# Two transformer layers: relative-position attention, then causal attention with gated experts

A Trainium2 kernel in raw Bass, and a series of changes to it. Each change is traced through the code, then its result is given.

For each of eight images the kernel runs layer 0 (attention over 1024 tokens, six heads in three pairs, with relative-position rows) and layer 1 (causal attention, then four gated experts). SP moves data and spills operands to DRAM scratch. PE fills the PSUM score slots and ACT turns them into exponentials. Pool splits operands into levels while DVE does norms, residuals and maxima. All five programs sit in one `Block` and are ordered by semaphores. Those in `INCS` start at `START` = 2, and `upto` computes their counts per image and stage; the few for the set-up, such as `ones_set`, start at 0. In layer 0 each pair's score operand lies in one of two slots of `qs_raw`; its height rows hold one quarter per half `c` and are replaced midway through the pair, counted by `turn_in`.

## The inputs

The reference program's inputs, by name, type and shape:

~~~text
x: float32 [8, 32, 32, 96]
L0_conv_qkv_w: float32 [96, 288]
L0_conv_qkv_b: float32 [288]
L0_conv_proj_w: float32 [96, 96]
L0_conv_proj_b: float32 [96]
L0_conv_rel_pos_h: float32 [63, 16]
L0_conv_rel_pos_w: float32 [63, 16]
L1_attn_w_attn: float32 [96, 288]
L1_attn_w_proj: float32 [96, 96]
L1_ffn_gate_w: float32 [96, 4]
L1_ffn_gate_b: float32 [4]
L1_ffn_w1: float32 [4, 96, 384]
L1_ffn_b1: float32 [4, 384]
L1_ffn_w2: float32 [4, 384, 96]
L1_ffn_b2: float32 [4, 96]
~~~

## The kernel

This version passes the check below. Parts that the changes do not touch are left out, as marked.

~~~python
from contextlib import ExitStack
import concourse.bass as bass
from concourse import mybir
F32 = mybir.dt.float32
F32R = mybir.dt.float32r
BF16 = mybir.dt.bfloat16
ALU = mybir.AluOpType
ACT = mybir.ActivationFunctionType
AX = mybir.AxisListType.X
B, HS, WS, C = 8, 32, 32, 96
T = HS * WS
NH, HD = 6, 16
P = 128
NT = T // P
HALF = 512
NC = T // HALF
PAIRS = NH // 2
NE, HID = 4, 384
HJ = HID // P
GROUP = C // 32
SCALE = HD ** -0.5
BIG = 1.0e30
WIN = 2 * HS - 1
QUARTERS, QROWS = 4, HS // 4
W_HI, MAX_ROW, W_LO, H_HI, H_LO, QK_ROWS = 0, HS - 1, HS, 2 * HS, 2 * HS + QROWS, 2 * HS + 2 * QROWS
S_PARTS = ((0, 2), (0, 3), (1, 2))
R_H_LO, R_W_LO, R_H_HI, R_W_HI = 0, HS, 2 * HS, 3 * HS
PAIR_LOADS = 16 * (2 * (4 + 3) + 3)
GN_EPS, LN_EPS, GATE_EPS = 1e-5, 1e-5, 1e-9
REL_STEP = 4
REL_FILLS = HS // (2 * REL_STEP)
ATT_FILLS = NH * NT
Q_SLOTS = (0, 0, 1, 1, 0, 2)
K_SLOTS = (0, 1, 0, 1, 2, 0)
C_ID, C_GRP, C_TIE, C_S1, C_S2, C_END = 0, 128, 224, 240, 241, 242
STAGES = ("p_gn", "p_qkv0", "gn", "attn1", "p_rel", "lead", "turn", "last_turn", "attn0", "qkv0", "attn0b", "norm", "mix")
LEAD = 6
QKV_AT = 2 * NT + 2
def max_cols(layer, t, kc):
    return max(0, min(HALF, (t + 1) * P - kc * HALF)) if layer else HALF
def max_steps(layer, heads):
    return [(h, t, kc) for h in heads for t in range(NT) for kc in range(NC) if max_cols(layer, t, kc)]
MAX_STEPS = {"attn0": max_steps(0, range(2, NH)), "attn1": max_steps(1, range(2, NH)), "lead": max_steps(0, range(2))}
PER_PAIR = [len(MAX_STEPS[s]) // (PAIRS - 1) for s in ("attn0", "attn1")]
LEAD_EARLY = 8
MAXES = [("max", i) for i in range(2 * NT)]
def seq(text):
    names = {"u": "up", "d": "down", "b": "back", "m": "max", "R": "rel", "H": "rhi", "L": "rlo", "v": "val0", "V": "val", "q": "qk"}
    return [(names.get(w.rstrip("0123456789"), w.rstrip("0123456789")), int(w.lstrip("abcdefghijklmnopqrstuvwxyzRHLV") or 0))
            for w in text.split()]
MIX = seq("gate gates u0 u1 R0 d0 H0 L0 H1 L1 v0 u2 d1 v1 ln den R1 u3 d2 u4 H2 L2 u5 res H3 d3 nrm L3 u6 d4 d5 tr R2 H4 L4 q0 q1 lev V0 "
# ... lines 52 to 62 left out
def parts(kind):
    return [p for p in ("rel", "a", "next_mix") if there(p, kind)]
def part_of(what):
    return "a" if what[0] in ("up", "down", "back", "gate", "gates") else "rel" if what[0] in ("rel", "rhi", "rlo", "val0") else "next_mix"
def steps(stage, kind):
    return [x for x in MIX if part_of(x) in parts(kind)]
def fills(stage, kind):
    return [x for x in steps(stage, kind) if x[0] in ("up", "max", "tmax", "res", "tr", "qk", "val", "val0")]
def by_act(what):
    return what[0] in ("up", "tr", "tmax", "val", "val0")
_ATT = {"attn0": 1, "attn1": 1}
_PROJ = {"norm": 1, "next_mix": 1}
_DEN = {"turn": 1, "next_mix": 1}
_GN = {"p_gn": 1, "gn": 1}
_LEVELS = {"next_mix": 2}
_QKV0 = {"p_qkv0": 2, "qkv0": 2}
_NORMS = {**_GN, **_PROJ}
INCS = {
# ... lines 81 to 116 left out
START = 2
def kind_of(it):
    if it is None:
        return "first"
    return "body" if not isinstance(it, int) else {0: "second", B - 2: "pre", B - 1: "last"}.get(it, "body")
def incs(sem, stage, kind):
    table = INCS[sem]
    if stage == "mix":
        return sum(table.get(p, 0) for p in parts(kind))
    return table.get(stage, 0) if there(stage, kind) else 0
def before(sem, stage, kind):
    return sum(incs(sem, s, kind) for s in STAGES[:STAGES.index(stage)])
def total(sem, kind):
    return before(sem, "mix", kind) + incs(sem, "mix", kind)
PER = {s: total(s, "body") for s in INCS}
def upto(sem, it, stage, n):
    kind = kind_of(it)
    here = START + before(sem, stage, kind) + n
    if it is None:
        return here
    here += total(sem, "first")
    if kind == "second":
        return here
    if kind == "last":
        return here + total(sem, "second") + (B - 3) * PER[sem] + total(sem, "pre")
    return it * PER[sem] + (total(sem, "second") - PER[sem] + here)
def att_t(layer, n):
    return ("attn0b", n - QKV_AT) if layer == 0 and n >= QKV_AT else (f"attn{layer}", n)
def att_m(layer, p):
    return ("attn1", p - 1) if layer else ("attn0", p - 1) if p else ("lead", 0)
def tile_at(layer, t):
    return t % NC * (NT // NC) + t // NC if layer else t
def next_layer0(it):
    return kind_of(it) in ("first", "second", "body")
def next_lead(it):
    return kind_of(it) != "last"
def t_slot(stage, n):
    return n % 2
def s_bank(stage, n):
    return n % 2
def q_from(layer, kt):
    return kt * P if layer else 0
def build(nc, x_tok, x_t, consts, hots, masks, w_qkv0, b_qkv0, w_p0, b_p0, rel_h, rel_w, w_qkv1, w_p1, gate_w, gate_b,
          w1, b1, w2, b2, out):
    with ExitStack() as ctx:
        def sb(name, shape, dt=F32):
            return ctx.enter_context(nc.sbuf_tensor(name, shape, dt))
        def ps(name, shape):
            return ctx.enter_context(nc.psum_tensor(name, shape, F32))
        sems = {n: ctx.enter_context(nc.semaphore(n)) for n in INCS}
# ... lines 167 to 214 left out
        const_in = ctx.enter_context(nc.semaphore("const_in"))
        setup = ctx.enter_context(nc.semaphore("setup"))
        first_in = ctx.enter_context(nc.semaphore("first_in"))
        ones_set = ctx.enter_context(nc.semaphore("ones_set"))
        first_x = ctx.enter_context(nc.semaphore("first_x"))
# ... lines 220 to 282 left out
        scr = nc.dram_tensor("scr", [C, 2, 3, T], BF16).ap()
        scr32 = nc.dram_tensor("scr32", [C, 4, T], F32).ap()
        scr_d = scr.rearrange("(h d) s l t -> d s l h t", d=HD)
        scr1 = nc.dram_tensor("scr1", [C, 2, 3, T], BF16).ap()
        scr1_d = scr1.rearrange("(h d) s l t -> d s l h t", d=HD)
        scr32_d = scr32.rearrange("(h d) s t -> d s h t", d=HD)
        scr_rel = nc.dram_tensor("scr_rel", [P, NH, T], F32).ap()
        loads = [
            (au[0:2 * HS, :], hots), (probs[:, 0, 0:2 * P], masks), (wqkv[1][:, :], w_qkv1),
            (wp[0][0:C, :], w_p0), (wp[0][C:C + 1, :], b_p0), (wp[1][:, :], w_p1), (gw[0:C, :], gate_w),
            (gw[C:C + 1, :], gate_b),
            (w1s[0:C, :].rearrange("c (e h) -> c e h", e=NE), w1.rearrange("e c h -> c e h")),
            (w1s[C:C + 1, :], b1), (w2s[:, :, :], w2.rearrange("e (j p) c -> p (e j) c", p=P)), (b2s[:, :], b2),
            (relf, rel_h), (relf_w, rel_w),
        ]
        w_hots = hots[HS:2 * HS - 1, :]
        loads += [(il[a:a + WS - 1, :], w_hots) for a in (W_HI, W_LO)]
        loads += [(il[a:a + QROWS, n * QROWS * WS:(n + 1) * QROWS * WS], hots[0:QROWS, 0:QROWS * WS])
                  for a in (H_HI, H_LO) for n in range(QUARTERS)]
        first_loads = [(cst[:, :], consts), (wqkv[0][0:C, :], w_qkv0), (wqkv[0][C:C + 1, :], b_qkv0)]
        n_setup, n_ones = 28, 8
        block = ctx.enter_context(nc.Block())
        @block.sync
        def _(sp):
            for sem in sems.values():
                sp.sem_inc(sem, START)
            sp.dma_start(xg[0:C, :], x_t[0]).then_inc(first_x, 16)
            for dst, src in first_loads:
                sp.dma_start(dst, src).then_inc(first_in, 16)
            sp.wait_ge(ones_set, 2)
            for dst, src in loads:
                sp.dma_start(dst, src).then_inc(const_in, 16)
            def fill_slots(dst, src_d, s, slots, heads, done):
                for n, l in enumerate(slots):
                    sp.dma_start(dst[n * HD:(n + 1) * HD, heads, :], src_d[:, s, l, heads]).then_inc(done, 16)
            def gather(it, layer, p):
                sp.wait_ge(o_free, upto("o_free", it, f"attn{layer}", p + 1))
                for hh in range(2):
                    for c in range(NC):
                        h, j = 2 * p + hh, 32 * (2 * hh + c)
                        rows, cols = slice(h * HD, (h + 1) * HD), slice(c * HALF, (c + 1) * HALF)
                        a, b = (j + HD, j) if hh else (j, j + HD)
                        sp.dma_start(au[rows, cols], ot[a:a + HD, p, :]).then_inc(au_in, 16)
                        sp.dma_start(lb[rows, cols], ot[b:b + HD, p, :]).then_inc(au_in, 16)
            def spill_levels(it, st):
                sp.wait_ge(lvl3, upto("lvl3", it, st, 1))
                sp.dma_start(scr[:, 0], split[:, 0]).then_inc(spill_q, 16)
                sp.wait_ge(lvl3, upto("lvl3", it, st, 2))
                sp.dma_start(scr[:, 1, 0:2], split[:, 1, 0:2]).then_inc(spill_k, 16)
                sp.wait_ge(spill_q, upto("spill_q", it, st, 16))
                sp.wait_ge(spill_k, upto("spill_k", it, st, 16))
                fill_slots(qr, scr_d, 0, Q_SLOTS, slice(0, NH), qr_in)
            def spill_wide(it, st):
                sp.wait_ge(wide3, upto("wide3", it, st, 1))
                sp.dma_start(scr32[:, 0], rest_of[0]).then_inc(spill_q, 16)
                sp.dma_start(scr32[:, 1], raw_of[0]).then_inc(spill_q, 16)
                sp.wait_ge(wide3, upto("wide3", it, st, 2))
                sp.dma_start(scr32[:, 2], rest_of[1]).then_inc(spill_k, 16)
                sp.dma_start(scr32[:, 3], raw_of[1]).then_inc(spill_k, 16)
                sp.wait_ge(spill_q, upto("spill_q", it, st, 48))
                sp.wait_ge(spill_k, upto("spill_k", it, st, 48))
            def operands0():
                fill_slots(qa, scr_d, 0, Q_SLOTS[:4], slice(0, NH), ab_in)
                fill_slots(ka, scr_d, 1, K_SLOTS[:4], slice(0, NH), ab_in)
            def quarter(p, c, n, done):
                heads, rows = slice(2 * p, 2 * p + 2), slice(n * QROWS, (n + 1) * QROWS)
                sp.dma_start(qs_raw[H_HI:H_HI + QROWS, p % 2, c], scr_rel[R_H_HI:R_H_HI + HS][rows, heads]).then_inc(done, 16)
                sp.dma_start(qs_raw[H_LO:H_LO + QROWS, p % 2, c], scr_rel[R_H_LO:R_H_LO + HS][rows, heads]).then_inc(done, 16)
            def load_pair(p):
                heads, slot, done = slice(2 * p, 2 * p + 2), p % 2, pair_in[p % 2]
                for c in range(2):
                    sp.dma_start(qs_raw[W_HI:W_HI + WS - 1, slot, c], scr_rel[R_W_HI:R_W_HI + WS - 1, heads]).then_inc(done, 16)
                    sp.dma_start(qs_raw[W_LO:W_LO + WS - 1, slot, c], scr_rel[R_W_LO:R_W_LO + WS - 1, heads]).then_inc(done, 16)
                    quarter(p, c, c, done)
                    for n, (q, _) in enumerate(S_PARTS):
                        a = QK_ROWS + n * HD
                        sp.dma_start(qs_raw[a:a + HD, slot, c], scr32_d[:, q, heads]).then_inc(done, 16)
                for n, (_, k) in enumerate(S_PARTS):
                    a = QK_ROWS + n * HD
                    sp.dma_start(ks_raw[a:a + HD, slot], scr32_d[:, k, heads]).then_inc(done, 16)
            def turn_quarter(it, p, c):
                st, n = att_t(0, (p * NT + 2 * c + 1) * 2 + 1)
                sp.wait_ge(t_full, upto("t_full", it, st, n + 1))
                quarter(p, c, c + 2, turn_in[c])
            def relative(it, st):
                sp.wait_ge(rel_free, upto("rel_free", it, st, incs("rel_free", st, kind_of(it))))
                sp.dma_start(scr_rel[:, 0:3], rel_raw[:, 0:3]).then_inc(spill_rel, 16)
                sp.dma_start(scr_rel[:, 3:NH], rel_raw[:, 3:NH]).then_inc(spill_rel, 16)
            def first_pairs(it, st):
                sp.wait_ge(spill_rel, upto("spill_rel", it, st, 32))
                sp.wait_ge(rel_lead_bf, upto("rel_lead_bf", it, st, NH))
                load_pair(0)
                load_pair(1)
            def slots1(it):
                sp.wait_ge(lvl3, upto("lvl3", it, "mix", 1))
                sp.dma_start(scr1[:, 0], split[:, 0]).then_inc(spill_q, 16)
                sp.wait_ge(lvl3_k1, upto("lvl3_k1", it, "mix", 1))
                sp.dma_start(scr1[:, 1], split[:, 1]).then_inc(spill_k, 16)
                sp.wait_ge(spill_q, upto("spill_q", it, "mix", 16))
                sp.wait_ge(rel_full, upto("rel_full", it, "mix", incs("rel_full", "mix", kind_of(it))))
                fill_slots(qr, scr1_d, 0, Q_SLOTS, slice(0, 2), l1_first)
                sp.wait_ge(spill_k, upto("spill_k", it, "mix", 16))
                fill_slots(kr, scr1_d, 1, K_SLOTS, slice(0, 2), l1_first)
                fill_slots(qr, scr1_d, 0, Q_SLOTS, slice(2, NH), l1_in)
                fill_slots(kr, scr1_d, 1, K_SLOTS, slice(2, NH), l1_in)
            def load_x(row):
                sp.dma_start(xg[0:C, :], x_t[row]).then_inc(xt_in, 16)
            def attention1(it):
                if next_layer0(it):
                    load_x(it + 2)
                if next_lead(it):
                    first_pairs(it - 1 if it else None, "mix")
                for p in range(PAIRS):
                    gather(it, 1, p)
            def attention0(it, row):
                sp.wait_ge(t_free, upto("t_free", it, "attn0", 0))
                sp.dma_start(x0[:, :, :], x_tok[row]).then_inc(x0_in, 16)
                turn_quarter(it, 0, 0)
                turn_quarter(it, 0, 1)
                st, n = att_t(0, 2 * NT - 1)
                sp.wait_ge(t_full, upto("t_full", it, st, n + 1))
                load_pair(2)
                gather(it, 0, 0)
                turn_quarter(it, 1, 0)
                turn_quarter(it, 1, 1)
                if next_layer0(it):
                    spill_levels(it, "qkv0")
                gather(it, 0, 1)
                if next_layer0(it):
                    sp.wait_ge(pair_in[0], upto("pair_a_in", it, "attn0", 2 * PAIR_LOADS))
                    spill_wide(it, "qkv0")
                turn_quarter(it, 2, 0)
                turn_quarter(it, 2, 1)
                if next_layer0(it):
                    operands0()
                gather(it, 0, 2)
                slots1(it)
                if next_layer0(it):
                    relative(it, "mix")
            def store(it, row):
                sp.wait_ge(y_free, upto("y_free", it, "mix", NE))
                sp.dma_start(out[row], x2[:, :, :]).then_inc(out_done, 16)
            sp.wait_ge(ta_free, upto("ta_free", None, "p_qkv0", 2))
            load_x(1)
            spill_levels(None, "p_qkv0")
            spill_wide(None, "p_qkv0")
            operands0()
            relative(None, "p_rel")
            first_pairs(None, "p_rel")
            attention0(None, 0)
            attention1(0)
            attention0(0, 1)
            store(0, 0)
            for it in range(1, B - 2):
                attention1(it)
                attention0(it, it + 1)
                store(it, it)
            attention1(B - 2)
# ... lines 441 to 447 left out
        def _(pe):
            mm = nc.tensor.matmul
            def take_t(it, stage, n):
                pe.wait_ge(t_free, upto("t_free", it, stage, n - 1))
                return psT[:, t_slot(stage, n), :]
# ... lines 453 to 462 left out
            def qk(layer, o, s):
                k, w, x = C + 1 - layer, wqkv[layer], (xg, xnt)[layer]
                for c in range(NC):
                    last = mm(o[0:C, c * HALF:(c + 1) * HALF], w[0:k, s * C:(s + 1) * C],
                              x[0:k, c * HALF:(c + 1) * HALF], start=True, stop=True)
                last.then_inc(t_full, 1)
            def val(layer, o, half):
                k, w, x = C + 1 - layer, wqkv[layer], (xg, xnt)[layer]
                for i in range(4):
                    t = 4 * half + i
                    last = mm(o[:, i * C:(i + 1) * C], x[0:k, t * P:(t + 1) * P], w[0:k, 2 * C:3 * C],
                              start=True, stop=True)
                last.then_inc(t_full, 1)
            def bias(it, stage, g):
                q_cols = qr[0:C, :, :].rearrange("c h (a b) -> c h a b", b=WS)
# ... lines 478 to 511 left out
            def transpose_max(it, layer, p):
                ms, n = att_m(layer, p)
                pe.wait_ge(rowmax, upto("rowmax", it, ms, n + 1))
                pe.wait_ge(m_free, upto("m_free", it, ms, n))
                mm(psM[0:2 * NT, 0:P], mrow[:, p % 2, :], ident, is_transpose=True, start=True,
                   stop=True).then_inc(m_full, 1)
            def attention(it, layer):
                st, v = f"attn{layer}", vs[layer]
                def scores(p, kt, hh, between):
                    h, q0, keys = 2 * p + hh, q_from(layer, kt), slice(kt * P, (kt + 1) * P)
                    ts, n = att_t(layer, (p * NT + kt) * 2 + hh)
# ... lines 523 to 527 left out
                    for c in range(NC):
# ... lines 529 to 537 left out
                        if c == NC - 1:
                            last.then_inc(t_full, 1)
                        between()
                def values(p, kt):
# ... lines 542 to 568 left out
                for p in range(PAIRS):
# ... lines 570 to 576 left out
                    def between():
                        points[0] += 1
                        until = min(len(ahead), len(ahead) * points[0] // (5 * (NT - 2)))
                        for stage, fill in ahead[sent[0]:until]:
                            if stage == "lead" and fill == 0:
                                pe.wait_ge(ab_in, upto("ab_in", it, "lead", 0))
                                pe.wait_ge(rel_lead_bf, upto("rel_lead_bf", it, "lead", 0))
                            max_scores(it, stage, fill)
                        sent[0] = until
                    if layer == 0:
                        pe.wait_ge(negmax_in, upto("negmax_in", it, st, 32 * p))
                        pe.wait_ge(pair_in[p % 2], upto(("pair_a_in", "pair_b_in")[p % 2], it, st, PAIR_LOADS * (p // 2 + 1)))
                    else:
                        pe.wait_ge(negmax_in, upto("negmax_in", it, st, 16 * p))
                    for kt in range(NT):
                        if layer == 0 and kt in (4, 6):
                            c = kt // 2 % 2
                            pe.wait_ge(turn_in[c], upto(("turn_a_in", "turn_b_in")[c], it, st, 32 * (p + 1)))
                        for hh in range(2):
                            scores(p, kt, hh, between)
# ... lines 597 to 638 left out
            def tr(it, stage, layer):
                pe.wait_ge(xn_tok_ready, upto("xn_tok_ready", it, stage, 1))
                o = take_mixed(it, stage, ("tr", layer))
                for t in range(NT):
                    last = mm(o[0:C, t * P:(t + 1) * P], xn_tok[:, t, :], ident, is_transpose=True, start=True,
                              stop=True)
                last.then_inc(t_full, 1)
            def gate_scores(it):
                pe.wait_ge(s_free, upto("s_free", it, "mix", 0))
                pe.wait_ge(m_free, upto("m_free", it, "mix", 0))
                for t in range(NT):
                    last = mm(psM[:, t * NE:(t + 1) * NE], xf[:, t * P:(t + 1) * P], gw[:, :], start=True, stop=True)
                last.then_inc(m_full, 1)
# ... lines 652 to 686 left out
            def first_maxima(it, stage, i):
                o, (h, t) = take_mixed(it, stage, ("max", i)), divmod(i, NT)
                q, k, rows, layer = qr, kr, C, 1
                for c in range(NC):
# ... lines 691 to 696 left out
                    if diagonal:
                        last = mm(o[:, c * HALF + n - P:c * HALF + n], ident_b[:, :], mask_q[:, :], start=False,
                                  stop=True)
                last.then_inc(t_full, 1)
            def mix(it):
                for what, n in steps("mix", kind_of(it)):
# ... lines 703 to 736 left out
            def first_rows(it, st):
                fs = fills(st, kind_of(it))
                reduced = len([f for f in fs[:fs.index(("max", 2 * NT - 1)) + 1] if not by_act(f)])
                pe.wait_ge(t_free, upto("t_free", it, st, reduced))
                o = take_mixed(it, st, ("tmax", 0))
                mm(o[0:2 * NT, 0:P], mrow[:, 0, :], ident, is_transpose=True, start=True, stop=True).then_inc(t_full, 1)
            def group_means(it, st):
                pe.wait_ge(gstat, upto("gstat", it, st, 1))
                mm(psM[0:C, 256:258], group, gst[:, :], start=True, stop=True).then_inc(gsum_full, 1)
# ... lines 746 to 753 left out
            def prologue():
                pe.wait_ge(first_in, 16 * len(first_loads))
                group_means(None, "p_gn")
                pe.wait_ge(ones_set, 3)
                next_qkv(None, "p_qkv0")
                group_means(None, "gn")
                pe.wait_ge(gsum_free, upto("gsum_free", None, "gn", 1))
                pe.wait_ge(const_in, 16 * len(loads))
                pe.wait_ge(setup, n_setup)
                pe.wait_ge(ones_set, n_ones)
                pe.wait_ge(qr_in, upto("qr_in", None, "p_rel", 0))
                for g in range(REL_FILLS):
                    bias(None, "p_rel", g)
                pe.wait_ge(ab_in, upto("ab_in", None, "lead", 0))
                pe.wait_ge(rel_lead_bf, upto("rel_lead_bf", None, "lead", 0))
                pe.wait_ge(rel_free, upto("rel_free", None, "lead", 0))
                for fill in range(len(MAX_STEPS["lead"])):
# ... lines 771 to 788 left out
            mix(B - 1)
        def rel_views(dst, base, g, u):
            j = 2 * HS * u
            o = psOM[j:j + 2 * HS, :, :].rearrange("p b (i r) -> p (b i) r", r=256)[:, :, 0:NH * HS]
# ... lines 793 to 798 left out
        def _(act):
            A = nc.scalar.activation
            def rstd_guess(it, stage, v, lnv, y):
                act.wait_ge(var_ready, upto("var_ready", it, stage, 1))
                A(lnv, v, ACT.Ln).then_inc(ln_var, 1)
                act.wait_ge(ln_var, upto("ln_var", it, stage, 1))
                A(y, lnv, ACT.Exp, scale=-0.5).then_inc(rs0, 1)
            def exp_table():
                nc.scalar.preload_act_table_set("natural_log_exp_and_others")
            def keep_qk(it, stage, s):
                if s == 0:
                    act.wait_ge(spill_q, upto("spill_q", it, stage, 0))
                    act.wait_ge(spill_k, upto("spill_k", it, stage, 0))
                act.wait_ge(t_full, upto("t_full", it, stage, s + 1))
                A(raw_of[s], psT[0:C, t_slot(stage, s), :], ACT.Copy,
                  scale=(1.0, SCALE)[s]).then_inc(r_free if stage == "qkv0" else t_free, 1)
            def levels_a(it, stage, s):
                n = fills(stage, kind_of(it)).index(("qk", s))
                if s == 0:
                    act.wait_ge(spill_q, upto("spill_q", it, stage, 0))
                    act.wait_ge(spill_k, upto("spill_k", it, stage, 0))
                act.wait_ge(t_full, upto("t_full", it, stage, n + 1))
                A(split[:, s, 0, :], psT[0:C, t_slot(stage, n), :], ACT.Copy, scale=(1.0, SCALE)[s]).then_inc(lvl1, 1)
            def keep_values(it, stage, layer, b):
                n = 2 + b if stage == "p_qkv0" else fills(stage, kind_of(it)).index(("val" if layer else "val0", b))
                act.wait_ge(t_full, upto("t_full", it, stage, n + 1))
                pairs = vs[layer][:, 4 * b:4 * b + 4].rearrange("p t g (s d) -> p (t g) s d", d=HD)
                A(pairs[:, :, 0:3:2], psT[:, t_slot(stage, n), 0:4 * C].rearrange("p (g s d) -> p g s d", s=2, d=HD),
                  ACT.Copy).then_inc(ta_free, 1)
            def levels_b(it, stage, s):
                fs = fills(stage, kind_of(it))
                freed = len([f for f in fs[:fs.index(("qk", s)) + 1] if not by_act(f)])
                act.wait_ge(t_free, upto("t_free", it, stage, freed))
                A(split[:, s, 1, :], res_of[s][0:C, :], ACT.Copy).then_inc(lvl2, 1)
            def neg_max(it, layer, p):
                ms, n = att_m(layer, p)
                act.wait_ge(m_full, upto("m_full", it, ms, n + 1))
                act.wait_ge(negmax_in, upto("negmax_in", it, ms, 16 * max(p - 2, 0) if layer else 0))
                A(negm[layer][:, p % 2, :], psM[0:2 * NT, 0:P], ACT.Copy, scale=-1.0).then_inc(m_free, 1)
                act.wait_ge(m_free, upto("m_free", it, ms, n + 1))
                if layer == 0 and p == 0:
                    act.wait_ge(spill_rel, upto("spill_rel", it, ms, 0))
                rows = [qr[C:C + 1, 2 * p:2 * p + 2, :]] if layer else [qs_raw[MAX_ROW:MAX_ROW + 1, p % 2, c] for c in range(2)]
                for row in rows:
                    act.dma_start(row.rearrange("o h (t q) -> o (h t) q", q=P),
                                  negm_raw[layer][:, p % 2, :]).then_inc(negmax_in, 16)
            def first_negated(it, st):
                fs = fills(st, kind_of(it))
                fill = fs.index(("tmax", 0))
                act.wait_ge(t_full, upto("t_full", it, st, fill + 1))
                act.wait_ge(negmax_in, upto("negmax_in", it, st, 0))
                A(negm[1][:, 0, :], psT[0:2 * NT, t_slot(st, fill), 0:P], ACT.Copy, scale=-1.0).then_inc(ta_free, 1)
# ... lines 851 to 853 left out
            def attention(it, layer):
                st = f"attn{layer}"
                def evacuate(p):
                    if layer == 0 and p == 0 and it is not None:
                        act.wait_ge(att_ready, upto("att_ready", it, "attn0", 0))
                    act.wait_ge(p_used, upto("p_used", it, st, 2 * NT * (p + 1)))
                    act.wait_ge(au_in, upto("au_in", it, st, 0))
                    A(ot[:, p, :], psO, ACT.Copy).then_inc(o_free, 1)
                if layer == 1:
                    exp_table()
                for p in range(PAIRS):
                    next_q = layer == 0 and next_layer0(it)
                    for kt in range(NT):
                        for hh in range(2):
                            n = (p * NT + kt) * 2 + hh
                            ts, m = att_t(layer, n)
                            act.wait_ge(t_full, upto("t_full", it, ts, m + 1))
                            act.wait_ge(p_used, upto("p_used", it, st, max(n - 3, 0)))
                            q0 = q_from(layer, kt)
                            A(probs[:, n % 4, q0:T], psT[:, t_slot(ts, m), q0:T], ACT.Exp).then_inc(t_free, 1)
                        if kt == 0 and p >= 1:
                            evacuate(p - 1)
                        if next_q and p == 1 and kt == 0:
                            for s in range(2):
                                keep_qk(it, "qkv0", s)
                        if kt == NT - 2 and p + 1 < PAIRS:
                            neg_max(it, layer, p + 1)
                        elif kt == NT - 2 and layer == 1 and next_lead(it):
# ... lines 882 to 889 left out
            def den(it, stage):
                act.wait_ge(au_in, upto("au_in", it, stage, 0))
                act.wait_ge(lvl3, upto("lvl3", it, stage, 0))
                A(il[:, :], lb[:, :], ACT.Ln).then_inc(lnl, 1)
                act.wait_ge(lnl, upto("lnl", it, stage, 1))
                A(il[:, :], il[:, :], ACT.Exp, scale=-1.0).then_inc(il0, 1)
            def rel_high(it, stage, k):
                g, u = divmod(k, 2)
# ... lines 898 to 901 left out
                rows, cols = rel_views(rel, R_H_HI, g, u)
                A(rows[0], rows[1], ACT.Copy).then_inc(rel_lead, 1)
                A(cols[0], cols[1], ACT.Copy).then_inc(rel_lead, 1)
            def tr(it, stage, layer):
                n = fills(stage, kind_of(it)).index(("tr", layer))
                act.wait_ge(t_full, upto("t_full", it, stage, n + 1))
                A(xnt[0:C, :], psT[0:C, t_slot(stage, n), :], ACT.Copy).then_inc(ta_free, 1)
            def gelu(it, stage, n):
# ... lines 910 to 912 left out
                if done >= 0 and used % HJ == HJ - 1:
                    act.wait_ge(s_full, upto("s_full", it, stage, 2 * (done + 1)))
                elif done >= 0:
                    act.wait_ge(h_used, upto("h_used", it, stage, (HJ - 1) * done + used % HJ + 1))
                act.wait_ge(t_full, upto("t_full", it, stage, fill + 1))
                A(hbuf[:, n % 4, :], psT[:, t_slot(stage, fill), :], ACT.Gelu).then_inc(ta_free, 1)
            def expert_out(it, stage, x):
                i = x
                act.wait_ge(y_full, upto("y_full", it, stage, max(i - 1, 0)))
                for c in range(NC):
                    act.wait_ge(s_full, upto("s_full", it, stage, 2 * i + c + 1))
                    A(yts[x % 2][:, c * HALF:(c + 1) * HALF], psS[0:C, c, :], ACT.Identity,
                      bias=b2s[:, x:x + 1]).then_inc(s_free, 1)
# ... lines 926 to 961 left out
            rstd_guess(None, "gn", gm[:, 3:4], gm[:, 4:5], gm[:, 5:6])
            act.wait_ge(const_in, 16 * len(loads))
            act.wait_ge(setup, n_setup)
            act.wait_ge(ones_set, n_ones)
            for k in range(2 * REL_FILLS):
                rel_high(None, "p_rel", k)
# ... lines 968 to 981 left out
            den(B - 1, "turn")
            rstd_guess(B - 1, "norm", sm[:, 5, :], sm[:, 6, :], sm[:, 7, :])
            mix(B - 1)
        @block.gpsimd
        def _(pool):
            def level3(it):
                pool.wait_ge(lvl2, upto("lvl2", it, "mix", 1))
                nc.gpsimd.tensor_tensor(split[:, 0, 2, :], res_of[0][0:C, :], split[:, 0, 1, :],
                                        ALU.subtract).then_inc(lvl3, 1)
                pool.wait_ge(lvl3, upto("lvl3", it, "mix", 1))
            def operand_parts(it, stage):
                g, links = nc.gpsimd, [0]
                def link(ins):
                    links[0] += 1
                    ins.then_inc(lev_chain, 1)
                    pool.wait_ge(lev_chain, upto("lev_chain", it, stage, links[0]))
                for s in range(2):
                    if stage == "qkv0":
                        pool.wait_ge(r_free, upto("r_free", it, stage, s + 1))
                    else:
                        pool.wait_ge(t_free, upto("t_free", it, stage, s + 1))
                    link(g.tensor_copy(split[:, s, 0, :], raw_of[s]))
                    link(g.tensor_tensor(rest_of[s], raw_of[s], split[:, s, 0, :], ALU.subtract))
                    last = g.tensor_copy(split[:, s, 1, :], rest_of[s])
                    if s == 0:
                        link(last)
                        last = g.tensor_tensor(split[:, 0, 2, :], rest_of[0], split[:, 0, 1, :], ALU.subtract)
                    last.then_inc(lvl3, 1)
                pool.wait_ge(lvl3, upto("lvl3", it, stage, 2))
                for s in range(2):
                    high, low = rest_of[s].bitcast(F32R), raw_of[s].bitcast(F32R)
                    link(g.tensor_copy(high, raw_of[s]))
                    g.tensor_tensor(low, raw_of[s], rest_of[s], ALU.subtract).then_inc(wide3, 1)
                    pool.wait_ge(wide3, upto("wide3", it, stage, s + 1))
                assert links[0] == incs("lev_chain", stage, kind_of(it)), links
            def lead_rows(it, stage):
                pool.wait_ge(rel_lead, upto("rel_lead", it, stage, incs("rel_lead", stage, kind_of(it))))
                pool.wait_ge(s_full, upto("s_full", it, "lead" if it is None else "mix", 0))
                for h in range(NH):
                    nc.gpsimd.tensor_copy(qa[R_H_HI:P, h, :], rel_raw[R_H_HI:P, h, :]).then_inc(rel_lead_bf, 1)
                pool.wait_ge(rel_lead_bf, upto("rel_lead_bf", it, stage, NH))
            def den(it):
                g = nc.gpsimd
                pool.wait_ge(il0, upto("il0", it, "turn", 1))
                g.tensor_tensor(lb[:, :], lb[:, :], il[:, :], ALU.mult).then_inc(pool_chain, 1)
                pool.wait_ge(pool_chain, upto("pool_chain", it, "turn", 1))
                g.tensor_tensor(lb[:, :], lb[:, :], il[:, :], ALU.mult).then_inc(pool_chain, 1)
                g.tensor_tensor(att[0:C, :], il[:, :], il[:, :], ALU.add).then_inc(pool_chain, 1)
                pool.wait_ge(pool_chain, upto("pool_chain", it, "turn", 3))
                g.tensor_tensor(il[:, :], att[0:C, :], lb[:, :], ALU.subtract).then_inc(pool_chain, 1)
                pool.wait_ge(pool_chain, upto("pool_chain", it, "turn", 4))
                g.tensor_tensor(att[0:C, :], il[:, :], au[:, :], ALU.mult).then_inc(att_ready, 1)
            nc.gpsimd.memset(il[0:WS, :], 1.0).then_inc(ones_set, 1)
            nc.gpsimd.memset(il[WS:2 * WS, :], 0.0).then_inc(ones_set, 1)
            for ones in (xg[C:C + 1, :], xnt[C:C + 1, :], xf[C:C + 1, :], att[C:C + 1, :], kr[C:C + 1, :, :]):
                nc.gpsimd.memset(ones, 1.0).then_inc(ones_set, 1)
            pool.wait_ge(ones_set, n_ones - 1)
            nc.gpsimd.memset(qs_raw[:, 1, 1], 0.0).then_inc(ones_set, 1)
            operand_parts(None, "p_qkv0")
            lead_rows(None, "p_rel")
            operand_parts(None, "qkv0")
            level3(None)
            lead_rows(None, "mix")
            den(0)
            operand_parts(0, "qkv0")
            level3(0)
# ... lines 1048 to 1056 left out
        def _(dve):
            V = nc.vector
            done = [0]
            def ready(ins):
                done[0] += 1
                ins.then_inc(setup, 1)
                dve.wait_ge(setup, done[0])
            def constants():
                dve.wait_ge(const_in, 16 * len(loads))
                dve.wait_ge(first_in, 16 * len(first_loads))
                hot = au[0:2 * HS, :]
# ... lines 1068 to 1095 left out
            def link(it, stage, ins):
                key = (it, stage)
                count[key] = count.get(key, 0) + 1
                ins.then_inc(dve_chain, 1)
                dve.wait_ge(dve_chain, upto("dve_chain", it, stage, count[key]))
            def newton(it, stage, v, y, tmp, out):
                dve.wait_ge(rs0, upto("rs0", it, stage, 1))
                link(it, stage, V.tensor_tensor(tmp, y, y, ALU.mult))
                link(it, stage, V.tensor_tensor(tmp, tmp, v, ALU.mult))
                link(it, stage, V.tensor_scalar(tmp, tmp, -0.5, 1.5, ALU.mult, ALU.add))
                link(it, stage, V.tensor_tensor(out, y, tmp, ALU.mult))
# ... lines 1107 to 1129 left out
            def group_norm(it, st):
                newton(it, st, gm[:, 3:4], gm[:, 5:6], gm[:, 6:7], gm[:, 7:8])
                V.tensor_scalar(xg[0:C, :], xg[0:C, :], gm[:, 0:1], gm[:, 7:8], ALU.subtract,
                                ALU.mult).then_inc(xnt_gn, 1)
            def residual(it, stage, s):
                n = fills(stage, kind_of(it)).index(("qk", s))
                dve.wait_ge(lvl1, upto("lvl1", it, stage, s + 1))
                V.scalar_tensor_tensor(out=res_of[s][0:C, :], in0=psT[0:C, t_slot(stage, n), :],
                                       scalar=(1.0, SCALE)[s], in1=split[:, s, 0, :], op0=ALU.mult,
                                       op1=ALU.subtract).then_inc(t_free, 1)
# ... lines 1140 to 1152 left out
            def den(it, st):
                dve.wait_ge(il0, upto("il0", it, "turn" if st == "last_turn" else st, 1))
                link(it, st, V.tensor_tensor(lb[:, :], lb[:, :], il[:, :], ALU.mult))
                link(it, st, V.scalar_tensor_tensor(out=il[:, :], in0=lb[:, :], scalar=2.0, in1=il[:, :],
                                                op0=ALU.subtract, op1=ALU.mult))
                V.scalar_tensor_tensor(out=att[0:C, :], in0=il[:, :], scalar=-1.0, in1=au[:, :], op0=ALU.mult,
                                       op1=ALU.mult).then_inc(att_ready, 1)
            def res(it, st, layer):
                old, new = ((x0, x1), (x1, x2))[layer]
                new_b, old_b = (x[:, :, :].rearrange("p (b t) c -> p b (t c)", b=NC) for x in (new, old))
                if layer == 0:
                    dve.wait_ge(x0_in, upto("x0_in", it, st, 0))
                    n = fills(st, kind_of(it)).index(("res", layer))
                    dve.wait_ge(t_full, upto("t_full", it, st, n + 1))
                    o = psT[:, t_slot(st, n), :].rearrange("p (b r) -> p b r", b=NC)[:, :, 0:4 * C]
                    V.tensor_tensor(new_b, o, old_b, ALU.add).then_inc(t_free, 1)
# ... lines 1169 to 1200 left out
                def over(row):
                    return row.unsqueeze(2).to_broadcast([P, NT, NE])
# ... lines 1203 to 1206 left out
                def over(row):
                    return row.unsqueeze(2).to_broadcast([P, NT, NE])
# ... lines 1209 to 1243 left out
            def norm(it):
                res(it, "norm", 1)
                nrm(it, "norm", 1)
                for b in range(NC):
                    dve.wait_ge(s_full, upto("s_full", it, "norm", 2 + b + 1))
                    V.tensor_copy(xf[0:C, b * HALF:(b + 1) * HALF], psS[0:C, b, :]).then_inc(s_free, 1)
# ... lines 1250 to 1282 left out
            def attention1(it):
                per = PER_PAIR[1]
                maxima(it, "attn1", range(per))
                if next_layer0(it):
                    group_stats(it, "gn")
                    maxima(it, "attn1", range(per, per + 6))
                    group_var(it, "gn")
                    maxima(it, "attn1", range(per + 6, per + 22))
                    group_norm(it, "gn")
                    maxima(it, "attn1", range(per + 22, 2 * per))
                else:
                    maxima(it, "attn1", range(per, 2 * per))
                if next_lead(it):
                    maxima(it, "lead", range(len(MAX_STEPS["lead"])))
            def attention0(it):
                maxima(it, "attn0", range(2 * PER_PAIR[0]))
# ... lines 1299 to 1341 left out
def _hots(np):
    key = np.arange(T)
    return np.concatenate([key[None, :] // WS == np.arange(HS)[:, None],
                           key[None, :] % WS == np.arange(WS)[:, None]]).astype(np.float32)
def _masks(np):
    i, j = np.arange(P)[:, None], np.arange(P)[None, :]
    return np.concatenate([np.where(j > i, -BIG, 0), np.where(i > j, -BIG, 0)], 1).astype(np.float32)
def kernel(x, L0_conv_qkv_w, L0_conv_qkv_b, L0_conv_proj_w, L0_conv_proj_b, L0_conv_rel_pos_h, L0_conv_rel_pos_w,
# ... lines 1350 to 1353 left out
    def table(r):
        return np.tile(np.asarray(r)[::-1].T, (len(K_SLOTS), 1))
# ... lines 1356 to 1370 left out
    args = [nc.dram_tensor(n, a.shape, mybir.dt.from_np(a.dtype), kind="ExternalInput").ap()
            for n, a in arrays.items()]
    out = nc.dram_tensor("out", (B, P, NT, C), F32, kind="ExternalOutput").ap()
# ... lines 1374 to 1378 left out
~~~

## The check

Each version is built for the chip and then run in the instruction-level simulator with its race detector on. The run must end, and the outputs must be finite and agree with the reference within bounds. A version can fail by a data race (a PSUM bank conflict among them), a semaphore race, a deadlock, NaN or inf, wrong values, a read of memory that it has not written, or a refusal by the build. The simulator fills memory that was never written with NaN and refuses most reads of bytes that still belong to an earlier tile.

## Change 1, to the kernel above

~~~diff
--- before.py
+++ after.py
@@ -368,7 +368,6 @@
                 sp.wait_ge(rel_free, upto("rel_free", it, st, incs("rel_free", st, kind_of(it))))
                 sp.dma_start(scr_rel[:, 0:3], rel_raw[:, 0:3]).then_inc(spill_rel, 16)
                 sp.dma_start(scr_rel[:, 3:NH], rel_raw[:, 3:NH]).then_inc(spill_rel, 16)
-            def first_pairs(it, st):
                 sp.wait_ge(spill_rel, upto("spill_rel", it, st, 32))
                 sp.wait_ge(rel_lead_bf, upto("rel_lead_bf", it, st, NH))
                 load_pair(0)
@@ -390,8 +389,6 @@
             def attention1(it):
                 if next_layer0(it):
                     load_x(it + 2)
-                if next_lead(it):
-                    first_pairs(it - 1 if it else None, "mix")
                 for p in range(PAIRS):
                     gather(it, 1, p)
             def attention0(it, row):
@@ -428,7 +425,6 @@
             spill_wide(None, "p_qkv0")
             operands0()
             relative(None, "p_rel")
-            first_pairs(None, "p_rel")
             attention0(None, 0)
             attention1(0)
             attention0(0, 1)
@@ -1019,7 +1015,6 @@
                 pool.wait_ge(s_full, upto("s_full", it, "lead" if it is None else "mix", 0))
                 for h in range(NH):
                     nc.gpsimd.tensor_copy(qa[R_H_HI:P, h, :], rel_raw[R_H_HI:P, h, :]).then_inc(rel_lead_bf, 1)
-                pool.wait_ge(rel_lead_bf, upto("rel_lead_bf", it, stage, NH))
             def den(it):
                 g = nc.gpsimd
                 pool.wait_ge(il0, upto("il0", it, "turn", 1))
~~~

The change folds `first_pairs` into `relative`, so SP loads pairs 0 and 1 right after the spill instead of in `attention1`, and drops Pool's closing `rel_lead_bf` wait in `lead_rows`. Two things are to be checked: whether SP's earlier `rel_lead_bf` wait depends on no work queued behind it, and whether Pool's instructions after `lead_rows` need none of its copies to be complete.

`rel_lead_bf` is raised by six copies in `lead_rows`, which wait for `rel_lead` and for an `s_full` count from before the mix (from before `lead` where `it` is `None`). When SP reaches its wait it has passed `rel_free` at full count and spilled all 128 rows of `rel_raw`, so ACT's writes behind `rel_lead` are done. `slots1` has also waited for the `lvl3` that `level3` raises. What is queued behind, `store`, `load_x` and the layer 1 gathers, feeds none of this. The slots are free too: `gather(it, 0, 2)` waited for the third `o_free`, hence for 48 `p_used`.

After `lead_rows(None, "p_rel")` Pool runs `operand_parts(None, "qkv0")`, which waits for `r_free`. ACT raises it in pair 1, after scores that PE issued behind `pair_in`, and SP started those loads after `rel_lead_bf`. After `lead_rows(None, "mix")` comes `den(0)`, which waits for `il0`. ACT's `den` waits for `au_in` first, and those gathers stand behind `relative` on SP. In both cases the six copies are complete.

Verdict: it passes the check.

Result: the version passed the check.

## Change 2, on top of change 1

~~~diff
--- before.py
+++ after.py
@@ -369,7 +369,6 @@
                 sp.dma_start(scr_rel[:, 0:3], rel_raw[:, 0:3]).then_inc(spill_rel, 16)
                 sp.dma_start(scr_rel[:, 3:NH], rel_raw[:, 3:NH]).then_inc(spill_rel, 16)
                 sp.wait_ge(spill_rel, upto("spill_rel", it, st, 32))
-                sp.wait_ge(rel_lead_bf, upto("rel_lead_bf", it, st, NH))
                 load_pair(0)
                 load_pair(1)
             def slots1(it):
@@ -984,7 +983,6 @@
                 pool.wait_ge(lvl2, upto("lvl2", it, "mix", 1))
                 nc.gpsimd.tensor_tensor(split[:, 0, 2, :], res_of[0][0:C, :], split[:, 0, 1, :],
                                         ALU.subtract).then_inc(lvl3, 1)
-                pool.wait_ge(lvl3, upto("lvl3", it, "mix", 1))
             def operand_parts(it, stage):
                 g, links = nc.gpsimd, [0]
                 def link(ins):
@@ -1008,7 +1006,6 @@
                     high, low = rest_of[s].bitcast(F32R), raw_of[s].bitcast(F32R)
                     link(g.tensor_copy(high, raw_of[s]))
                     g.tensor_tensor(low, raw_of[s], rest_of[s], ALU.subtract).then_inc(wide3, 1)
-                    pool.wait_ge(wide3, upto("wide3", it, stage, s + 1))
                 assert links[0] == incs("lev_chain", stage, kind_of(it)), links
             def lead_rows(it, stage):
                 pool.wait_ge(rel_lead, upto("rel_lead", it, stage, incs("rel_lead", stage, kind_of(it))))
@@ -1030,7 +1027,6 @@
             nc.gpsimd.memset(il[WS:2 * WS, :], 0.0).then_inc(ones_set, 1)
             for ones in (xg[C:C + 1, :], xnt[C:C + 1, :], xf[C:C + 1, :], att[C:C + 1, :], kr[C:C + 1, :, :]):
                 nc.gpsimd.memset(ones, 1.0).then_inc(ones_set, 1)
-            pool.wait_ge(ones_set, n_ones - 1)
             nc.gpsimd.memset(qs_raw[:, 1, 1], 0.0).then_inc(ones_set, 1)
             operand_parts(None, "p_qkv0")
             lead_rows(None, "p_rel")
~~~

The change removes SP's `rel_lead_bf` wait before `load_pair` in `relative`, and Pool's waits on `lvl3` in `level3`, on `wide3`, and on `ones_set` before the `qs_raw` memset. Two things are to be checked: whether every consumer of the Pool memsets is ordered after them by its `ones_set` count, and whether `lead_rows` has finished reading `rel_raw` before `load_pair` overwrites any memory it shares with `qs_raw`.

The eight memsets still raise `ones_set` to 8. SP takes 2 before its loads into `il`, PE takes 3 and later `n_ones`, and ACT takes `n_ones`. These consumers on other engines stay ordered. The removed `ones_set` wait was Pool's own.

`il[WS:2 * WS, :]` covers partitions 32 to 63 and `qs_raw[:, 1, 1]` covers them all, and now no Pool wait stands between the two memsets. The Trainium skill's page "GPSIMD Engine Reference" says a Q7 core starts its share of the next instruction while other cores still work on the previous one. It has core k serve partitions 16k to 16k + 15 of every instruction. Counted from each instruction's first partition, partitions 32 to 47 belong to core 0 in the first memset and to core 2 in the second. Two cores write one partition group unordered, which is a race although the bytes differ.

Two more risks come later than these memsets. `load_pair` no longer waits for `lead_rows` to finish reading `rel_raw`, and no `lvl3` wait on Pool separates `level3` from `lead_rows`, where partitions 64 to 95 fall to other cores.

Verdict: it fails with a data race.

Result: the version failed with a data race.

~~~text
RaceCondition: Serialization hazard (Pool instruction with Q7 core 0 writing SBUF partitions 32-47 then Pool instruction with Q7 core 2 writing SBUF partitions 32-47): the earlier instruction is Pool instruction #6 and engine Pool is only synchronized with Pool instructions through #4 when the current instruction issues; two Q7 cores both reading, or both writing, the same 16 SBUF partitions at the same time can corrupt data and hang the Pool engine (seen on trn2 hardware). Make the Pool engine wait for the earlier instruction's completion before it issues the current one.
Earlier instruction:
I-15821 :  PL Memset out=[dt.float32@il_set+32768:[[1024, 32], [1, 1024]]] mode=Const constant=0  update:S[ones_set]++1
Current instruction:
[cut]
~~~

## Change 3, on top of change 1

~~~diff
--- before.py
+++ after.py
@@ -369,7 +369,6 @@
                 sp.dma_start(scr_rel[:, 0:3], rel_raw[:, 0:3]).then_inc(spill_rel, 16)
                 sp.dma_start(scr_rel[:, 3:NH], rel_raw[:, 3:NH]).then_inc(spill_rel, 16)
                 sp.wait_ge(spill_rel, upto("spill_rel", it, st, 32))
-                sp.wait_ge(rel_lead_bf, upto("rel_lead_bf", it, st, NH))
                 load_pair(0)
                 load_pair(1)
             def slots1(it):
@@ -984,7 +983,6 @@
                 pool.wait_ge(lvl2, upto("lvl2", it, "mix", 1))
                 nc.gpsimd.tensor_tensor(split[:, 0, 2, :], res_of[0][0:C, :], split[:, 0, 1, :],
                                         ALU.subtract).then_inc(lvl3, 1)
-                pool.wait_ge(lvl3, upto("lvl3", it, "mix", 1))
             def operand_parts(it, stage):
                 g, links = nc.gpsimd, [0]
                 def link(ins):
@@ -1008,7 +1006,6 @@
                     high, low = rest_of[s].bitcast(F32R), raw_of[s].bitcast(F32R)
                     link(g.tensor_copy(high, raw_of[s]))
                     g.tensor_tensor(low, raw_of[s], rest_of[s], ALU.subtract).then_inc(wide3, 1)
-                    pool.wait_ge(wide3, upto("wide3", it, stage, s + 1))
                 assert links[0] == incs("lev_chain", stage, kind_of(it)), links
             def lead_rows(it, stage):
                 pool.wait_ge(rel_lead, upto("rel_lead", it, stage, incs("rel_lead", stage, kind_of(it))))
~~~

The change removes SP's `rel_lead_bf` wait before `load_pair` in `relative`, and Pool's own waits on `lvl3` in `level3` and on `wide3` in `operand_parts`. Two things are to be checked: whether `lead_rows` has finished reading `rel_raw` before `load_pair` overwrites any memory it shares with `qs_raw`, and whether later uses of `split` and `raw_of` are ordered after the Pool subtracts by other waits.

`rel_raw` holds 6 × 1024 floats per partition, as its spill into `scr_rel` shows, and `qs_raw` four blocks of 2 × 1024. In the version it starts from, a `rel_lead_bf` wait stands before `load_pair`, although Pool's copies write neither `scr_rel` nor `scr32`. It guards the destination: `qs_raw` lies over `rel_raw`, which is also why `neg_max` waits for `spill_rel`.

Now SP passes `rel_free`, spills, waits for `spill_rel` and runs `load_pair(0)`. Its first two transfers write rows below 64; the first transfer of `quarter(p, c, c, done)` then writes rows 64 to 71. `lead_rows` reads `rel_raw[R_H_HI:P, h, :]`, rows 64 to 127. Its copies raise only `rel_lead_bf`, which SP no longer awaits, so read and write are unordered from the first copy on.

Data readers of the subtracts hold: `slots1` waits for `lvl3` and `spill_wide` for `wide3`. A second risk is `level3` being unfinished when the mix's `lead_rows` starts, with shared partitions on different cores. The prologue's `load_pair` comes before it.

Verdict: it fails with a data race.

Result: the version failed with a data race.

~~~text
RaceCondition: Single-core race (core 0)
WRITE(qs) without proper synchronization with prior op READ(qs) which is Pool instruction #25, but this WRITE is only synchronized with Pool instructions through #24. The current op is SDMA packets on HWDGE queue of SP (qSPDynamicHW) engines 0,1,2,3,4,5,6,7 (#53 on engine 0).
Prior Instruction I-15852 :  PL TensorCopy wait:S[s_full]>=2 out=[dt.bfloat16@qa_set+393216:[[6144, 64], [1, 1024]]] in=[dt.float32@qs_set+524288:[[8192, 64], [1, 1024]]]  update:S[rel_lead_bf]++1
Current Instruction I-172 :  SP DMACopy out=[dt.float32@qs_set+524288:[[8192, 8], [1, 2048]]] in=[dt.float32@scr_rel_set+393216:[[6144, 8], [1, 2048]]] queue=qSPDynamicHW mode=Copy oob_is_err=True cce_op=AluOpType.bypass single_packet=False ant_dge_precooked=True  update:S[pair_a_in]+=16
~~~

## Change 4, on top of change 1

~~~diff
--- before.py
+++ after.py
@@ -400,16 +400,12 @@
                 sp.wait_ge(t_full, upto("t_full", it, st, n + 1))
                 load_pair(2)
                 gather(it, 0, 0)
-                turn_quarter(it, 1, 0)
-                turn_quarter(it, 1, 1)
                 if next_layer0(it):
                     spill_levels(it, "qkv0")
                 gather(it, 0, 1)
                 if next_layer0(it):
                     sp.wait_ge(pair_in[0], upto("pair_a_in", it, "attn0", 2 * PAIR_LOADS))
                     spill_wide(it, "qkv0")
-                turn_quarter(it, 2, 0)
-                turn_quarter(it, 2, 1)
                 if next_layer0(it):
                     operands0()
                 gather(it, 0, 2)
@@ -1015,6 +1011,7 @@
                 pool.wait_ge(s_full, upto("s_full", it, "lead" if it is None else "mix", 0))
                 for h in range(NH):
                     nc.gpsimd.tensor_copy(qa[R_H_HI:P, h, :], rel_raw[R_H_HI:P, h, :]).then_inc(rel_lead_bf, 1)
+                pool.wait_ge(rel_lead_bf, upto("rel_lead_bf", it, stage, NH))
             def den(it):
                 g = nc.gpsimd
                 pool.wait_ge(il0, upto("il0", it, "turn", 1))
~~~

The change removes the `turn_quarter` calls for pairs 1 and 2 from `attention0` and restores Pool's `rel_lead_bf` wait at the end of `lead_rows`. Two things are to be checked: whether the `turn_in` counts of `32 * (p + 1)` that PE waits for are reached for every pair, and whether the restored Pool wait names a count that its own copies reach.

`turn_quarter` alone raises `turn_in`, by two transfers of 16 per call, and only the pair 0 calls remain. Both semaphores therefore rise by 32 in a stage. PE asks for `32 * (p + 1)`: 32 in pair 0, which is met, and 64 at `kt` 4 of pair 1, which is not. PE parks there, in front of score (8 + 4)·2 = 24.

ACT has taken pair 1's earlier scores and waits for `t_full` of score 24. SP has passed `gather(it, 0, 0)` and `spill_levels`, whose operands come from `keep_qk` at `kt` 0 of pair 1. It parks in `gather(it, 0, 1)` for the second `o_free`. ACT raises that in `evacuate(1)`, reached at `kt` 0 of pair 2, behind score 24. SP's next `turn_quarter` is in the following `attention0`, behind that gather. PE needs SP, SP needs ACT, and ACT needs PE.

The restored Pool wait asks for `NH` = 6, and the six copies in front of it raise exactly 6. It plays no part in the circle.

Verdict: it deadlocks.

Result: the version deadlocked.

~~~text
DeadlockException: Deadlock detected!
simulate(): machine quiescent with 17 timeline(s) still parked — deadlock:
  core 0 I-12094: parked on SemWait { wait: SyncWait { sync_type: semaphore, id: 108, ant_name: Some("t_full"), wait_mode: sem_ge_imm, wait_value: Some(33), wait_reg: None }, receive_overhead_ns: 4 }
  core 0 I-15797: parked on SemWait { wait: SyncWait { sync_type: semaphore, id: 116, ant_name: Some("lvl2"), wait_mode: sem_ge_imm, wait_value: Some(3), wait_reg: None }, receive_overhead_ns: 35 }
  core 0 I-15800: parked on DeviceAcquire { device: Engine { engine: Pool, component: WAIT_STAGE }, role: OTHER, parts: DeviceParts { mask: 65535, mode: 0 } }
[cut]
~~~
